# Compressive-memory attention, cross retention and top-1 mixture-of-experts layer in float32

A Trainium2 kernel in raw Bass, and a series of changes to it. Each change is traced through the code, then its result is given.

The kernel runs in phases for attention, retention, gating, experts and a final normalisation, and within a phase cross-engine order is kept by explicit semaphore counts. The attention phase takes B = 32 items through `run_steps`, which peels the first two items, loops over the rest and ends with one draining step; the flag `two` marks the work of step t on item u = t - 1. In each step of the loop the Tensor engine projects, transposes and multiplies, the Scalar and Vector engines empty PSUM, and the Pool engine scales operands in SBUF. `sp` stores `qv_out` to `scratch_qv` in DRAM and loads it back in another layout into one of two `pos_qv` buffers, each with its own `qv_loaded` semaphore that gains 16 per load. `remember` then multiplies the two halves of `pos_qv[q]` into the memory term, which `evac_memory` moves to `lhs`.

## The inputs

The reference program's inputs, by name, type and shape:

~~~text
x: float32 [32, 128, 128]
ctx_1024: float32 [32, 128, 128]
L0_attn_Wq: float32 [128, 1024]
L0_attn_Wk: float32 [128, 1024]
L0_attn_Wv: float32 [128, 1024]
L0_attn_Wo: float32 [1024, 128]
L0_attn_betas: float32 [1, 16, 1, 64]
L0_xattn_Wq: float32 [128, 128]
L0_xattn_Wk: float32 [128, 128]
L0_xattn_Wv: float32 [128, 128]
L0_ffn_Wg: float32 [128, 8]
L0_ffn_bg: float32 [8]
L0_ffn_W1: float32 [8, 128, 512]
L0_ffn_b1: float32 [8, 512]
L0_ffn_W2: float32 [8, 512, 128]
L0_ffn_b2: float32 [8, 128]
~~~

## The kernel

This version passes the check below. Parts that the changes do not touch are left out, as marked.

~~~python
from contextlib import ExitStack
import numpy as np
import concourse.bass as bass
from concourse import mybir
F32 = mybir.dt.float32
F32R = mybir.dt.float32r
U32 = mybir.dt.uint32
ALU = mybir.AluOpType
ACT = mybir.ActivationFunctionType
X = mybir.AxisListType.X
P = 128
B = 32
D = 128
H = 16
SEG = 2
L = 64
DK = 64
C = 16
J = L // H
HF = C * DK
BANK = 512
EPS = 1e-5
SM_SCALE = 1.0 / np.sqrt(DK)
E = 8
HID = 512
FT = HID // P
G = 4
NG = B // G
NT = B + E - 1
def shape_constants():
# ... lines 31 to 49 left out
    def row(values):
        return np.tile(np.asarray(values, np.float32).reshape(1, -1), (P, 1))
# ... lines 52 to 61 left out
CONST_AT = {}
# ... lines 63 to 68 left out
NCONST = _at
def run_steps(eng, step, n, peeled=1):
    for i in range(peeled):
        step(i, 0, True, i > 0)
        step(i, 1, True, True)
    with eng.Fori(peeled, n // 2) as i:
        step(i, 0, True, True)
        step(i, 1, True, True)
    if n % 2:
        step(n // 2, 0, True, True)
    step(n // 2, n % 2, False, True)
def is_step(t, *values):
    return isinstance(t, int) and t in values
def norm_act(act, n, ready, sq_ready):
    act.wait_ge(ready, 3)
    act.activation(n["dev"][:, :], n["var"][:, :], ACT.Sqrt).then_inc(sq_ready, 1)
def norm_dve(dve, stats, n, ready, sq_ready):
    mean, var, rstd, tmp = (n[k][:, :] for k in ("mean", "var", "rstd", "tmp"))
    def col(c):
        return stats[:, :, c:c + 1].rearrange("p b o -> p (b o)")
# ... lines 89 to 93 left out
    dve.tensor_scalar(var, var, 1.0 / D, EPS, ALU.mult, ALU.add)
    dve.scalar_tensor_tensor(rstd, tmp, 0.25, tmp, ALU.mult, ALU.mult).then_inc(ready, 1)
    dve.wait_ge(ready, 2)
    dve.tensor_tensor(var, var, rstd, ALU.add).then_inc(ready, 1)
    dve.wait_ge(sq_ready, 1)
    dve.reciprocal(rstd, n["dev"][:, :]).then_inc(ready, 1)
    dve.wait_ge(ready, 4)
    dve.tensor_tensor(tmp, rstd, rstd, ALU.mult).then_inc(ready, 1)
    dve.wait_ge(ready, 5)
    dve.tensor_tensor(tmp, tmp, var, ALU.mult).then_inc(ready, 1)
    dve.wait_ge(ready, 6)
    dve.tensor_scalar(tmp, tmp, -0.5, 1.5, ALU.mult, ALU.add).then_inc(ready, 1)
    dve.wait_ge(ready, 7)
    dve.tensor_tensor(rstd, rstd, tmp, ALU.mult).then_inc(ready, 1)
    dve.wait_ge(ready, 8)
def attention_phase(nc, consts, const, r_all, stats, x, Wq, Wk, Wv, Wo, betas, scratch_qv, scratch_z):
    with ExitStack() as ctx:
        def sb(name, shape):
            return ctx.enter_context(nc.sbuf_tensor(name, shape, F32))
        def sem(name):
            return ctx.enter_context(nc.semaphore(name))
        def cst(name):
            return const[:, CONST_AT[name][0]:CONST_AT[name][1]]
        w_k, w_q, w_v = (ctx.enter_context(nc.sbuf_tensor(n, [P, 2, HF], F32R)) for n in ("w_k", "w_q", "w_v"))
        w_o = sb("w_o", [P, C // 2, D])
        xT = ctx.enter_context(nc.sbuf_tensor("xT", [P, B + 1, 2, P], F32R))
        x_cur = [ctx.enter_context(nc.sbuf_tensor(f"x_cur{i}", [P, 2, P], F32R)) for i in range(2)]
# ... lines 121 to 127 left out
        zg = sb("zg", [L, 2, DK])
        zg_all = sb("zg_all", [P, H, 2, DK])
        qT = sb("qT", [DK, P, C])
        kT = sb("kT", [DK, P, C])
        s_max = sb("s_max", [P, H])
        s_exp = sb("s_exp", [P, H, L])
        row_sum = sb("row_sum", [P, H])
        row_rec = sb("row_rec", [P, H])
        sq_sum = sb("sq_sum", [P, H])
        sq_rec = sb("sq_rec", [P, H])
        ps = sb("ps", [P, H, 2 * DK])
        psT = sb("psT", [P, H, P])
        pos_qv = [sb(f"pos_qv{i}", [P, H, 2 * DK]) for i in range(2)]
        lhs = sb("lhs", [P, SEG, H, DK])
        attT = sb("attT", [P, C // 2, P])
        raw = [psT[:, 0:HF // P, :], psT[:, HF // P:2 * HF // P, :], attT[:, :, :]]
        banks = [ctx.enter_context(nc.psum_tensor(f"bank{i}", [P, BANK], F32)) for i in range(8)]
        proj_bank, turn_bank, score_bank, mix_bank = banks[0:2], banks[2:4], banks[4:6], banks[6:8]
        qk_bank = turn_bank + score_bank
        XL = 4
        x_loaded = [sem(f"x_loaded{i}") for i in range(XL)]
        ident_loaded, const_loaded = sem("ident_loaded"), sem("const_loaded")
        wk_loaded, wq_loaded, wv_loaded, wo_loaded = (sem(n) for n in ("wk_loaded", "wq_loaded", "wv_loaded", "wo_loaded"))
        beta_loaded = sem("beta_loaded")
        xt_ready, xt_evac, xt_low, w_split = sem("xt_ready"), sem("xt_evac"), sem("xt_low"), sem("w_split")
        tanh_ready, gate_ready = sem("tanh_ready"), sem("gate_ready")
        x_pad, x_staged = sem("x_pad"), sem("x_staged")
        k_proj, q_proj, v_proj = sem("k_proj"), sem("q_proj"), sem("v_proj")
        k_evac, q_evac, v_evac = sem("k_evac"), sem("q_evac"), sem("v_evac")
        exp_cut, sk_ready, sq_ready, k_summed = sem("exp_cut"), sem("sk_ready"), sem("sq_ready"), sem("k_summed")
        zc_ready, z_rec, z_ready = sem("zc_ready"), sem("z_rec"), sem("z_ready")
        stored_qv, stored_z, z_loaded = sem("stored_qv"), sem("stored_z"), sem("z_loaded")
        qv_loaded = [sem(f"qv_loaded{i}") for i in range(2)]
        v_ready = sem("v_ready")
        turned, qT_evac = sem("turned"), sem("qT_evac")
        kT_early, kT_late = sem("kT_early"), sem("kT_late")
        scored, maxed, shifted, exped = sem("scored"), sem("maxed"), sem("shifted"), sem("exped")
        row_summed, row_inv, p_ready = sem("row_summed"), sem("row_inv"), sem("p_ready")
        sq_summed, sq_inv, sqn_ready = sem("sq_summed"), sem("sq_inv"), sem("sqn_ready")
# ... lines 167 to 172 left out
        def _(sp):
# ... lines 174 to 181 left out
            sp.dma_start(const[:, rest], consts[:, rest]).then_inc(const_loaded, 16)
            sp.dma_start(w_o[:, :, :], Wo.rearrange("(c p) m -> p c m", p=P)).then_inc(wo_loaded, 16)
            def step(half, p, one, two):
                if not one:
                    return
                t = 2 * half + p
                sp.wait_ge(v_evac, t + 1)
                sp.wait_ge(sq_ready, t + 1)
                sp.dma_start(scratch_qv[bass.ds(t, 1)].rearrange("o p c e -> (o p) c e"), qv_out[:, :, :]).then_inc(stored_qv, 16)
                sp.wait_ge(stored_qv, 16 * (t + 1))
                for n in range(SEG):
                    src = scratch_qv[bass.ds(t, 1), n * L:(n + 1) * L]
                    sp.dma_start(pos_qv[p][n * L:(n + 1) * L, :, :],
                                 src.rearrange("o (h j) c e -> (o j c) h e", j=J)).then_inc(qv_loaded[p], 16)
                sp.wait_ge(z_ready, t + 1)
                sp.dma_start(scratch_z[bass.ds(t, 1)].rearrange("o h n v -> (o h) n v"), zg[0:L:J, :, :]).then_inc(stored_z, 16)
                if two:
                    sp.wait_ge(mem_evac, 4 * t)
                sp.wait_ge(stored_z, 16 * (t + 1))
                sp.dma_start(zg_all[L:, :, :, :], scratch_z[bass.ds(t, 1)].to_broadcast([L, H, 2, DK])).then_inc(z_loaded, 16)
            run_steps(sp, step, B)
        @block.gpsimd
        def _(pool):
            for j in range(J):
                pool.dma_start(gate[j:L:J, :], betas.rearrange("o h q v -> (o h) (q v)")).then_inc(beta_loaded, 16)
            pool.dma_start(ungate[:, :, :], betas.rearrange("o h q v -> (o q) h v").to_broadcast([P, H, DK])).then_inc(beta_loaded, 16)
            def stage_x(t, p):
                if not is_step(t, 0, 1):
                    pool.wait_ge(v_proj, 2 * (t - 1))
                pool.tensor_copy(x_cur[p][:, :, :], xT[:, bass.ds(t, 1), :, :].rearrange("p o a c -> p (o a) c")).then_inc(x_staged, 1)
            pool.memset(xT[:, B:B + 1, :, :].bitcast(F32), 0.0).then_inc(x_pad, 1)
            pool.wait_ge(x_pad, 1)
            pool.wait_ge(xt_low, B // 4)
            stage_x(0, 0)
            def step(half, p, one, two):
                t = 2 * half + p
                if one:
                    stage_x(t + 1, 1 - p)
                if two:
                    q = 1 - p
                    u = t - 1
                    pool.wait_ge(sq_inv, t)
                    if not is_step(u, 0):
                        pool.wait_ge(ps_turned, 4 * u)
                    pool.tensor_tensor(ps[:, :, DK:], pos_qv[q][:, :, 0:DK],
                                       sq_rec[:, :].unsqueeze(2).to_broadcast([P, H, DK]), ALU.mult).then_inc(sqn_ready, 1)
                    if is_step(u, 0):
                        pool.wait_ge(gate_ready, 2)
                    if not is_step(u, 0):
                        pool.wait_ge(att_ready, 4 * u)
                    pool.wait_ge(sqn_ready, t)
                    for n in range(SEG):
                        s = slice(n * L, (n + 1) * L)
                        pool.tensor_tensor(lhs[0:L, 1 - n, :, :], pos_qv[q][s, :, DK:], ungate[s, :, :], ALU.mult).then_inc(v_ready, 1)
                        pool.wait_ge(v_ready, 2 * u + n + 1)
                if one:
                    for hh in range(2):
                        pool.wait_ge(row_inv, 2 * t + hh + 1)
                        if hh == 0 and not is_step(t, 0):
                            pool.wait_ge(ps_turned, 4 * t)
                        s = slice(8 * hh, 8 * hh + 8)
                        pool.tensor_tensor(ps[:, s, 0:DK], s_exp[:, s, :],
                                           row_rec[:, s].unsqueeze(2).to_broadcast([P, 8, L]), ALU.mult).then_inc(p_ready, 1)
            run_steps(pool, step, B)
        @block.tensor
        def _(pe):
# ... lines 248 to 254 left out
            def attend(w, f):
                n, hh = f // 2, f % 2
                if f == 0:
                    pe.wait_ge(v_ready, 2 * w + 2)
                    pe.wait_ge(psT_evac, 4 * w + 4)
                    pe.wait_ge(mem_evac, 4 * w + 4)
# ... lines 261 to 267 left out
            def output(w):
                pe.wait_ge(att_evac, 4 * w + 4)
                for c in range(C // 2):
                    last = pe.matmul(proj_bank[1][:, 0:D], attT[:, c, :], w_o[:, c, :], start=(c == 0), stop=(c == C // 2 - 1))
                last.then_inc(out_ready, 1)
            def step(half, p, one, two):
# ... lines 274 to 278 left out
                def project(bank, w, hh, done):
                    for i, (a, b) in enumerate(((0, 0), (0, 1), (1, 0))):
                        last = pe.matmul(bank[hh][:, :], x_cur[p][:, a, :], w[:, b, hh * BANK:(hh + 1) * BANK],
                                         start=(i == 0), stop=(i == 2))
                    last.then_inc(done, 1)
                def turn_qk(f):
                    if f >= 2 and not is_step(t, 0):
                        pe.wait_ge(shifted, 2 * t - 3 + f)
                    if f == 0:
                        pe.wait_ge(q_evac, 2 * t + 2)
                    for i in range(4):
                        last = pe.transpose(qk_bank[f][:, i * P:(i + 1) * P], qk_tok[:, 4 * f + i, :], cst("ident"))
                    last.then_inc(turned, 1)
# ... lines 292 to 295 left out
                        pe.wait_ge(qT_evac, 4 * t + f + 1)
                        pe.wait_ge(kT_early, 2 * t + f + 1)
                    else:
                        pe.wait_ge(psT_evac, 4 * u + f - 1)
                    if f == 0:
                        pe.wait_ge(sqn_ready, t)
                    if f % 2 == 0:
                        pe.wait_ge(p_ready, 2 * u + f // 2 + 1)
                    for i in range(4):
                        last = pe.transpose(turn_bank[f % 2][:, i * P:(i + 1) * P], ps[:, 4 * f + i, :], cst("ident"))
                    last.then_inc(ps_turned, 1)
                def remember(f):
                    if f == 0:
                        pe.wait_ge(qv_loaded[q], 32 * (hq + 1))
                        if not is_step(u, 0):
                            pe.wait_ge(att_evac, 4 * u - 1)
                    elif f == 1:
                        if not is_step(u, 0):
                            pe.wait_ge(att_evac, 4 * u)
                    else:
                        pe.wait_ge(mem_evac, 4 * u + f - 1)
                    for i in range(4):
                        for n, k in ((0, P), (1, L)):
                            at = (2 * i + n) * DK
                            last = pe.matmul(mix_bank[f % 2][DK:, at:at + DK], pos_qv[q][0:k, 4 * f + i, 0:DK],
                                             pos_qv[q][0:k, 4 * f + i, DK:], start=True, stop=True)
                    last.then_inc(mem_ready, 1)
                def score(hh):
                    if hh == 0:
                        pe.wait_ge(qT_evac, 4 * t + 4)
                        pe.wait_ge(kT_early, 2 * t + 2)
                        pe.wait_ge(kT_late, 2 * t + 2)
                    for i in range(8):
                        if i == 0:
                            tok = J * 8 * hh
                            pe.matmul(score_bank[hh][:, 0:L], qT[:, tok:tok + 2 * J, :], kT[:, tok:tok + J, :],
                                      start=True, stop=True)
                        for n in range(1 if i == 0 else 0, SEG):
                            tok = n * L + J * (8 * hh + i)
                            last = pe.matmul(score_bank[hh][n * L:(n + 1) * L, i * L:(i + 1) * L],
                                             qT[:, tok:tok + J, :], kT[:, tok:tok + J, :], start=True, stop=True)
                    last.then_inc(scored, 1)
                if one:
                    pe.wait_ge(x_staged, t + 1)
                    if not is_step(t, 0):
                        pe.wait_ge(z_rec, t)
# ... lines 342 to 378 left out
                if one:
# ... lines 380 to 384 left out
                    pe.matmul(proj_bank[0][:, 0:DK], cst("both"), k_sum[:, :], start=True, stop=True)
                    pe.matmul(proj_bank[0][:, DK:2 * DK], cst("first"), k_sum[:, :], start=True, stop=True).then_inc(zc_ready, 1)
                if two:
                    turn_ps(0)
# ... lines 389 to 412 left out
        def _(act):
# ... lines 414 to 416 left out
            def exp_scores(b, hh):
                act.wait_ge(shifted, 2 * b + hh + 1)
                s = slice(8 * hh, 8 * hh + 8)
                act.activation(s_exp[:, s, :], s_exp[:, s, :], ACT.Exp, scale=float(SM_SCALE)).then_inc(exped, 1)
            def evac_att(w, f):
                n, hh = f // 2, f % 2
                act.wait_ge(att_ready, 4 * w + f + 1)
                at = n * L + hh * 32
                src = mix_bank[f % 2][0:DK, :].rearrange("p (t c two) -> p two c t", c=C // 2, two=2)
                for odd in range(2):
                    last = act.activation(attT[odd * DK:(odd + 1) * DK, :, at:at + 32], src[:, odd, :, :], ACT.Copy)
                last.then_inc(att_evac, 1)
            def step(half, p, one, two):
# ... lines 430 to 432 left out
                def evac_qk(slot, hh):
                    proj, evac = ((q_proj, q_evac), (k_proj, k_evac))[slot]
                    bank = (turn_bank, proj_bank)[slot][hh][:, :].rearrange("p (c k) -> p c k", c=8)
                    s = slice(slot * DK, (slot + 1) * DK)
                    c = slice(8 * hh, 8 * hh + 8)
                    act.wait_ge(proj, 2 * t + hh + 1)
                    if hh == 0 and slot == 1 and not is_step(t, 0):
                        act.wait_ge(turned, 4 * t)
                        act.wait_ge(sq_ready, t)
                        act.wait_ge(k_summed, t)
                    act.activation(e_qk[:, c, s], bank, ACT.Exp)
                    act.activation(qk_tok[:, c, s], bank, ACT.Copy).then_inc(evac, 1)
# ... lines 445 to 454 left out
                for hh in range(2):
                    if one:
                        evac_qk(0, hh)
                    if three and hh == 1:
                        evac_att(t - 2, 1)
                for hh in range(2):
                    if one:
                        act.wait_ge(v_proj, 2 * t + hh + 1)
                        if hh == 0 and not is_step(t, 0):
                            act.wait_ge(stored_qv, 16 * t)
                        last = act.activation(qv_out[:, 8 * hh:8 * hh + 8, DK:], proj_bank[hh][:, :].rearrange("p (c k) -> p c k", c=8),
                                              ACT.Copy)
                        if hh == 1:
                            last.then_inc(v_evac, 1)
                    if three:
                        evac_att(t - 2, 2 + hh)
                if is_step(t, 0):
                    act.wait_ge(beta_loaded, 16 * (J + 1))
                    act.activation(gate[:, :], gate[:, :], ACT.Tanh, scale=0.5).then_inc(tanh_ready, 1)
                    act.activation(ungate[:, :, :], ungate[:, :, :], ACT.Tanh, scale=0.5).then_inc(tanh_ready, 1)
                if one:
                    for f in range(4):
                        act.wait_ge(turned, 4 * t + f + 1)
                        if f == 0 and not is_step(t, 0):
                            act.wait_ge(scored, 2 * t)
                        act.activation(qT[:, :, 4 * f:4 * f + 4],
                                       qk_bank[f][0:DK, :].rearrange("p (c s) -> p s c", c=4), ACT.Copy).then_inc(qT_evac, 1)
                        if f >= 2:
                            act.activation(kT[:, :, 4 * f:4 * f + 4],
                                           qk_bank[f][DK:, :].rearrange("p (c s) -> p s c", c=4), ACT.Copy).then_inc(kT_late, 1)
                if two:
                    for f in range(4):
                        act.wait_ge(ps_turned, 4 * u + f + 1)
                        if f == 0 and not is_step(u, 0):
                            act.wait_ge(att_ready, 4 * u)
                        act.activation(psT[:, 4 * f:4 * f + 4, :], turn_bank[f % 2][:, :].rearrange("p (h s) -> p h s", h=4),
# ... lines 491 to 498 left out
        def _(dve):
            def split_w(i):
                w = (w_k, w_q, w_v)[i]
                flat = raw[i].rearrange("p a b -> p (a b)")
                dve.wait_ge((wk_loaded, wq_loaded, wv_loaded)[i], 16)
                dve.tensor_copy(w[:, 0, :], flat).then_inc(w_split, 1)
                dve.wait_ge(w_split, 2 * i + 1)
                dve.tensor_tensor(w[:, 1, :], flat, w[:, 0, :].bitcast(F32), ALU.subtract).then_inc(w_split, 1)
# ... lines 507 to 512 left out
            def residual(b):
                dve.wait_ge(out_ready, b + 1)
                rb = r_all[:, bass.ds(b, 1), :].rearrange("p o d -> p (o d)")
                dve.tensor_tensor(rb, proj_bank[1][:, 0:D], rb, ALU.add).then_inc(res_ready, 1)
                dve.wait_ge(res_ready, b + 1)
                dve.wait_ge(gate_ready, 2)
                dve.bn_stats(stats[:, bass.ds(b, 1), :].rearrange("p o d -> p (o d)"), rb)
            def step(half, p, one, two):
# ... lines 521 to 524 left out
                def evac_k(f):
                    dve.wait_ge(turned, 4 * t + f + 1)
                    if f == 0 and not is_step(t, 0):
                        dve.wait_ge(scored, 2 * t)
                    dve.tensor_copy(kT[:, :, 4 * f:4 * f + 4],
                                    qk_bank[f][DK:, :].rearrange("p (c s) -> p s c", c=4)).then_inc(kT_early, 1)
                def evac_memory(f):
                    dve.wait_ge(mem_ready, 4 * u + f + 1)
                    if f == 0:
                        dve.wait_ge(z_loaded, 16 * t)
                        if not is_step(u, 0):
                            dve.wait_ge(att_ready, 4 * u)
                    s = slice(4 * f, 4 * f + 4)
                    dve.tensor_tensor(lhs[DK:, :, s, :].rearrange("p n h k -> p h n k"),
                                      mix_bank[f % 2][DK:, :].rearrange("p (h n k) -> p h n k", n=SEG, h=4),
                                      zg_all[L:, s, :, :], ALU.mult).then_inc(mem_evac, 1)
                if two:
                    dve.wait_ge(qv_loaded[q], 32 * (hq + 1))
                    if not is_step(u, 0):
                        dve.wait_ge(sqn_ready, u)
                    dve.tensor_reduce(sq_sum[:, :], pos_qv[q][:, :, 0:DK], X, ALU.add).then_inc(sq_summed, 1)
                    dve.wait_ge(sq_summed, t)
                    dve.reciprocal(sq_rec[:, :], sq_sum[:, :]).then_inc(sq_inv, 1)
                if one:
                    dve.wait_ge(k_evac, 2 * t + 2)
                    dve.tensor_scalar(e_qk[:, :, DK:], e_qk[:, :, DK:], 1.0, None, ALU.min).then_inc(exp_cut, 1)
                    dve.wait_ge(exp_cut, 2 * t + 1)
                    dve.scalar_tensor_tensor(e_qk[:, :, DK:], qk_tok[:, :, DK:], 1.0, e_qk[:, :, DK:],
                                             ALU.add, ALU.max).then_inc(sk_ready, 1)
                    dve.wait_ge(sk_ready, t + 1)
# ... lines 555 to 557 left out
                if one:
# ... lines 559 to 563 left out
                    if not is_step(t, 0, 1):
                        dve.wait_ge(v_ready, 2 * t - 2)
                    dve.scalar_tensor_tensor(qv_out[:, :, 0:DK], qk_tok[:, :, 0:DK], 1.0, e_qk[:, :, 0:DK],
                                             ALU.add, ALU.max).then_inc(sq_ready, 1)
# ... lines 568 to 571 left out
                if one:
                    if is_step(t, 0):
                        dve.wait_ge(tanh_ready, 2)
                        dve.tensor_scalar(ungate[:, :, :], ungate[:, :, :], -0.5, 0.5, ALU.mult, ALU.add).then_inc(gate_ready, 1)
                        dve.tensor_scalar(gate[:, :], gate[:, :], 0.5, 0.5, ALU.mult, ALU.add).then_inc(gate_ready, 1)
                        dve.wait_ge(gate_ready, 2)
                    dve.wait_ge(zc_ready, t + 1)
# ... lines 579 to 584 left out
                    dve.tensor_tensor(zg[:, :, :], z[:, :, :], gate[:, :].unsqueeze(1).to_broadcast([L, 2, DK]),
                                      ALU.mult).then_inc(z_ready, 1)
                if two:
                    evac_memory(0)
# ... lines 589 to 610 left out
def retention_phase(nc, const, r_all, stats, ctx_in, Wq, Wk, Wv, preload, sorted_x):
    with ExitStack() as ctx:
        def sb(name, shape):
            return ctx.enter_context(nc.sbuf_tensor(name, shape, F32))
        def sem(name):
            return ctx.enter_context(nc.semaphore(name))
        def cst(name):
            return const[:, CONST_AT[name][0]:CONST_AT[name][1]]
        def four(ap):
            return ap.unsqueeze(1).to_broadcast([P, G, P])
# ... lines 621 to 633 left out
        bank = {n: ctx.enter_context(nc.psum_tensor(f"r_{n}", [P, BANK], F32)) for n in names}
# ... lines 635 to 647 left out
        def _(sp):
# ... lines 649 to 651 left out
            def step(half, p, one, two):
                t = 2 * half + p
                if one:
                    if not is_step(t, 0, 1):
                        sp.wait_ge(cx_turned, t - 1)
                    sp.dma_start(cx[p][:, :, :], ctx_in[bass.ds(G * t, G)].rearrange("b p d -> p b d")).then_inc(cx_loaded[p], 16)
            run_steps(sp, step, NG)
            for target, source in preload:
# ... lines 660 to 664 left out
        def _(pool):
# ... lines 666 to 668 left out
            def step(half, p, one, two):
                t = 2 * half + p
                if one:
                    pool.wait_ge(x1_ready, t + 1)
                    pool.tensor_copy(r_all[:, bass.ds(G * t, G), :], x1[p][:, :, :]).then_inc(x1_kept, 1)
                    pool.wait_ge(scaled, 4 * t + 2)
                    if not is_step(t, 0, 1):
                        pool.wait_ge(scored, t - 1)
                    pool.tensor_tensor(qh[p][:, :, :], q_cos[:, :, :], q_sin[:, :, :], ALU.add).then_inc(qh_ready, 1)
                    pool.wait_ge(scaled, 4 * t + 4)
                    pool.tensor_tensor(kh[p][:, :, :], k_cos[:, :, :], k_sin[:, :, :], ALU.add).then_inc(kh_ready, 1)
            run_steps(pool, step, NG)
        @block.tensor
        def _(pe):
            def step(half, p, one, two):
# ... lines 684 to 708 left out
                if one:
# ... lines 710 to 713 left out
                    for n, (name, w, src) in enumerate((("q", wq, x1T), ("qr", wq_rot, x1T), ("k", wk, cxT), ("kr", wk_rot, cxT))):
# ... lines 715 to 718 left out
                        pe.matmul(bank[name][:, :], w[:, :], src[:, :, :].rearrange("p g t -> p (g t)"),
                                  start=True, stop=True).then_inc(projected, 1)
                    for i in range(G):
                        last = pe.matmul(bank["x1t"][:, i * P:(i + 1) * P], cxT[:, i, :], wv[:, :], start=True, stop=True)
# ... lines 723 to 750 left out
        def _(dve):
            norm_dve(dve, stats, norm, dev_in, dev_out)
            dve.wait_ge(w_loaded, 48)
            for w, rot in ((wq, wq_rot), (wk, wk_rot)):
                pairs = w[:, :].rearrange("p (i two) -> p i two", two=2)
                turned = rot[:, :].rearrange("p (i two) -> p i two", two=2)
                dve.tensor_scalar(turned[:, :, 0:1], pairs[:, :, 1:2], -1.0, None, ALU.mult).then_inc(rot_ready, 1)
                dve.tensor_copy(turned[:, :, 1:2], pairs[:, :, 0:1]).then_inc(rot_ready, 1)
            def residual(w):
                dve.wait_ge(out_done, w + 1)
                dve.wait_ge(x1_kept, w + 1)
                rb = r_all[:, bass.ds(G * w, G), :]
                dve.tensor_tensor(rb, bank["out"][:, :].rearrange("p (g t) -> p g t", g=G), rb, ALU.add).then_inc(r_ready, 1)
                dve.wait_ge(r_ready, w + 1)
                dve.wait_ge(w_loaded, 48)
                for i in range(G):
                    dve.bn_stats(stats[:, bass.ds(G * w + i, 1), :].rearrange("p o d -> p (o d)"),
                                 r_all[:, bass.ds(G * w + i, 1), :].rearrange("p o d -> p (o d)"))
            def step(half, p, one, two):
# ... lines 770 to 782 left out
                if two:
# ... lines 784 to 786 left out
                    dve.tensor_tensor(sc[:, :, :], bank["score"][:, :].rearrange("p (g t) -> p g t", g=G), four(cst("decay")),
                                      ALU.mult).then_inc(decayed, 1)
                if one:
                    for n, (name, table, dst) in enumerate((("q", "qcos", q_cos), ("qr", "qsin", q_sin),
# ... lines 791 to 794 left out
                        dve.tensor_tensor(dst[:, :, :], bank[name][:, :].rearrange("p (g t) -> p g t", g=G), four(cst(table)),
                                          ALU.mult).then_inc(scaled, 1)
            run_steps(dve, step, NG)
            residual(NG - 1)
def gate_phase(nc, const, r_all, x2_row, stats, top, tile_expert, biases, Wg, bg, b1, sorted_x):
    with ExitStack() as ctx:
        def sb(name, shape):
            return ctx.enter_context(nc.sbuf_tensor(name, shape, F32))
        def sem(name):
            return ctx.enter_context(nc.semaphore(name))
        def cst(name):
            return const[:, CONST_AT[name][0]:CONST_AT[name][1]]
# ... lines 807 to 818 left out
        place = ctx.enter_context(nc.sbuf_tensor("place", [P, B], U32))
        b1_bank = ctx.enter_context(nc.psum_tensor("b1_bank", [P, BANK], F32))
        rank_bank = ctx.enter_context(nc.psum_tensor("rank_bank", [P, 2, B, E], F32))
        turn = [ctx.enter_context(nc.psum_tensor(f"g_turn{i}", [P, BANK], F32)) for i in range(2)]
        logit_bank = [ctx.enter_context(nc.psum_tensor(f"g_logit{i}", [P, BANK], F32)) for i in range(2)]
# ... lines 824 to 831 left out
        def _(sp):
            sp.dma_start(wg[:, :], Wg).then_inc(w_loaded, 16)
            sp.dma_start(bg_rep[:, :], bg.rearrange("(o e) -> o e", o=1).to_broadcast([P, E])).then_inc(w_loaded, 16)
            sp.dma_start(b1_rows[:, :], b1.rearrange("e (f p) -> (e f) p", p=P)).then_inc(w_loaded, 16)
        @block.tensor
        def _(pe):
# ... lines 838 to 860 left out
            pe.matmul(rank_bank[:, 0, :, :].rearrange("p b e -> p (b e)"), cst("below"), flat, start=True, stop=True)
            pe.matmul(rank_bank[:, 1, :, :].rearrange("p b e -> p (b e)"), cst("ones"), flat, start=True, stop=True).then_inc(ranked, 1)
        @block.scalar
        def _(act):
            norm_act(act, norm, dev_in, dev_out)
            def step(half, p, one, two):
                t = 2 * half + p
                if one:
                    act.wait_ge(x2_turned, t + 1)
                    if not is_step(t, 0, 1):
                        act.wait_ge(gated, t - 1)
                    act.activation(x2T[p][:, :, :], turn[p][:, :].rearrange("p (g t) -> p g t", g=G), ACT.Copy).then_inc(x2T_evac, 1)
            run_steps(act, step, NG)
            act.wait_ge(done, 2)
            act.activation(ex[:, :, :], logits[:, :, :], ACT.Exp).then_inc(exp_done, 1)
        @block.gpsimd
        def _(pool):
            def step(half, p, one, two):
                t = 2 * half + p
                if one:
                    pool.wait_ge(x2_ready, t + 1)
                    pool.tensor_copy(x2_row[:, bass.ds(G * t, G), 0:D], x2[p][:, :, :]).then_inc(x2_kept, 1)
            run_steps(pool, step, NG)
            pool.tensor_copy(x2_row[:, :, D:].rearrange("p b o -> p (b o)"), cst("token_row")).then_inc(x2_kept, 1)
# ... lines 885 to 891 left out
        def _(dve):
# ... lines 893 to 896 left out
            def add_bias(w, p):
                dve.wait_ge(gated, w + 1)
                dve.tensor_tensor(logits[:, bass.ds(G * w, G), :], logit_bank[p][:, 0:G * E].rearrange("p (g e) -> p g e", e=E),
                                  bg_rep[:, :].unsqueeze(1).to_broadcast([P, G, E]), ALU.add).then_inc(logit_ready, 1)
# ... lines 901 to 915 left out
            def bc(t):
                return t[:, :].unsqueeze(2).to_broadcast([P, B, E])
# ... lines 918 to 926 left out
            dve.wait_ge(done, 4)
            dve.tensor_tensor(ex[:, :, :], ex[:, :, :], bc(inv), ALU.mult).then_inc(done, 1)
            dve.wait_ge(done, 5)
            dve.tensor_reduce(top[:, :], ex[:, :, :], X, ALU.max).then_inc(done, 1)
            dve.wait_ge(done, 6)
            dve.tensor_tensor(hot[:, :, :], ex[:, :, :], bc(top), ALU.is_equal).then_inc(done, 1)
            dve.wait_ge(done, 7)
            dve.tensor_scalar(hot[:, :, :], hot[:, :, :], -float(E), float(E), ALU.mult, ALU.add).then_inc(done, 1)
            dve.wait_ge(done, 8)
            dve.tensor_tensor(hot[:, :, :], hot[:, :, :], iota, ALU.add).then_inc(done, 1)
# ... lines 937 to 960 left out
            dve.tensor_tensor(by_expert[:, :, :], tiles[:, :].unsqueeze(1).to_broadcast([P, E, E]),
                              cst("upto").rearrange("p (e f) -> p e f", f=E), ALU.mult).then_inc(done, 1)
            dve.wait_ge(done, n + 5)
            dve.tensor_reduce(tile_end[:, :], by_expert[:, :, :], X, ALU.add).then_inc(done, 1)
# ... lines 965 to 969 left out
            dve.scalar_tensor_tensor(row_of[:, :, :], tile_start[:, :].unsqueeze(1).to_broadcast([P, B, E]), float(P),
                                     row_of[:, :, :], ALU.mult, ALU.add).then_inc(done, 1)
            dve.wait_ge(done, n + 8)
            dve.tensor_reduce(expert_f[:, :], after[:, :, :], X, ALU.add).then_inc(done, 1)
            dve.wait_ge(done, n + 9)
            dve.tensor_tensor(row_of[:, :, :], row_of[:, :, :], hot[:, :, :], ALU.mult).then_inc(done, 1)
            dve.wait_ge(done, n + 11)
            dve.tensor_reduce(place_f[:, :], row_of[:, :, :], X, ALU.add).then_inc(done, 1)
# ... lines 978 to 980 left out
def expert_phase(nc, const, w1, w2, biases, tile_expert, sorted_x, y_rows):
    with ExitStack() as ctx:
        def sb(name, shape):
            return ctx.enter_context(nc.sbuf_tensor(name, shape, F32))
        def sem(name):
            return ctx.enter_context(nc.semaphore(name))
        def two(name, shape):
            return [sb(f"{name}{i}", shape) for i in range(2)]
        def banks(name):
            return [ctx.enter_context(nc.psum_tensor(f"{name}{i}", [P, BANK], F32)) for i in range(2)]
# ... lines 991 to 995 left out
        row = [ctx.enter_context(nc.sbuf_tensor(f"row{i}", [P, 1], U32)) for i in range(2)]
# ... lines 997 to 1006 left out
        def expert_of(eng, t):
            return eng.value_load(tile_expert[0:1, bass.ds(t, 1)], min_val=0, max_val=E - 1)
        @block.sync
        def _(sp):
            rows = sorted_x.rearrange("(t p) d -> p t d", p=P)
            for i, ready in enumerate(x_loaded):
                a, z = cuts[i], cuts[i + 1]
                sp.dma_start(xs[:, a:z, :], rows[:, a:z, :]).then_inc(ready, 16)
        @block.gpsimd
        def _(pool):
# ... lines 1017 to 1019 left out
            def step(half, p, one, two):
                t = 2 * half + p
                if two:
# ... lines 1023 to 1026 left out
                    if not is_step(t, 1, 2):
                        pool.wait_ge(stored[q], 16 * (half if p == 1 else half - 1))
                    pool.tensor_copy(row[q][:, :], xs[:, bass.ds(u, 1), D:].rearrange("p o d -> p (o d)")).then_inc(row_ready, 1)
                    pool.wait_ge(row_ready, u + 1)
                    pool.wait_ge(y_added, u + 1)
# ... lines 1032 to 1038 left out
        def _(pe):
            def turn(t, p):
                pe.wait_ge(x_staged, t + 1)
                if not is_step(t, 0, 1):
                    pe.wait_ge(xT_evac, t - 1)
                pe.transpose(turn_bank[p][:, 0:P], x_cur[p][:, :], ident).then_inc(turned, 1)
# ... lines 1045 to 1072 left out
        def _(act):
            def stage_x(t, p):
                if not is_step(t, 0, 1):
                    act.wait_ge(turned, t - 1)
                    act.wait_ge(x_loaded[0], 16)
                act.activation(x_cur[p][:, :], xs[:, bass.ds(t, 1), 0:D].rearrange("p o d -> p (o d)"), ACT.Copy).then_inc(x_staged, 1)
            def stage_b(t, p):
                e = expert_of(act, t)
                if not is_step(t, 0, 1):
                    act.wait_ge(y_added, t - 1)
                    act.wait_ge(x_loaded[0], 16)
                act.activation(b_cur[p][:, :], biases[:, bass.ds(e, 1), :].rearrange("p o d -> p (o d)"), ACT.Copy).then_inc(b_staged, 1)
            stage_b(0, 0)
            act.wait_ge(x_loaded[0], 16)
# ... lines 1087 to 1110 left out
        def _(dve):
            def stage_w1(t, p):
                e = expert_of(dve, t)
                if not is_step(t, 0, 1):
                    dve.wait_ge(hid, 2 * (t - 1))
                dve.tensor_copy(w1_cur[p][:, :], w1[:, bass.ds(e, 1), :].rearrange("p o d -> p (o d)")).then_inc(w1_staged, 1)
            def evac(t, p):
                dve.wait_ge(turned, t + 1)
                dve.tensor_copy(xT[p][:, :], turn_bank[p][:, 0:P]).then_inc(xT_evac, 1)
# ... lines 1120 to 1137 left out
def finish_phase(nc, r_all, x2_row, stats, top, y_rows, out):
    with ExitStack() as ctx:
        def sb(name, shape):
            return ctx.enter_context(nc.sbuf_tensor(name, shape, F32))
        def sem(name):
            return ctx.enter_context(nc.semaphore(name))
# ... lines 1144 to 1153 left out
        def normalise(eng, g, done):
            for b in range(G * g, G * g + G):
                last = eng.tensor_scalar(o[:, b, :], r_all[:, b, :], norm["mean"][:, b:b + 1], norm["rstd"][:, b:b + 1],
                                         ALU.subtract, ALU.mult)
            last.then_inc(done, 1)
        @block.sync
        def _(sp):
            for g in range(NG):
                b = G * g
                sp.dma_start(y_tok[:, b:b + G, :], y_rows[b * P:(b + G) * P, :].rearrange("(b p) d -> p b d", p=P)).then_inc(y_loaded[g], 16)
            ready = {o_ready: 0, o_ready_pool: 0}
            for g in range(NG):
                by = o_ready_pool if g in pool_norms else o_ready
                ready[by] += 1
                sp.wait_ge(by, ready[by])
                sp.dma_start(out[G * g:G * g + G].rearrange("b p d -> p b d"), o[:, G * g:G * g + G, :]).then_inc(stored, 16)
            sp.wait_ge(stored, 16 * NG)
        @block.scalar
        def _(act):
            norm_act(act, norm, dev_in, dev_out)
        @block.gpsimd
        def _(pool):
            for n, g in enumerate(pool_adds):
                s = slice(G * g, G * g + G)
                pool.wait_ge(y_loaded[g], 16)
                pool.tensor_tensor(y_tok[:, s, :], y_tok[:, s, :], top[:, s].unsqueeze(2).to_broadcast([P, G, D]), ALU.mult).then_inc(scaled, 1)
                pool.wait_ge(scaled, n + 1)
                pool.tensor_tensor(r_all[:, s, :], y_tok[:, s, :], x2_row[:, s, 0:D], ALU.add).then_inc(added_pool, 1)
            pool.wait_ge(dev_in, 8)
            for g in pool_norms:
                normalise(pool, g, o_ready_pool)
# ... lines 1185 to 1207 left out
def build(nc, x, context, Wq, Wk, Wv, Wo, betas, xWq, xWk, xWv, Wg, bg, W1, b1, W2, b2, consts, out):
    with ExitStack() as ctx:
        const = ctx.enter_context(nc.sbuf_tensor("const", [P, NCONST], F32))
        r_all = ctx.enter_context(nc.sbuf_tensor("r_all", [P, B, D], F32))
        stats = ctx.enter_context(nc.sbuf_tensor("stats", [P, B, 6], F32))
        scratch_qv = nc.dram_tensor("scratch_qv", (B, P, C, 2 * DK), F32, kind="Internal").ap()
        scratch_z = nc.dram_tensor("scratch_z", (B, H, 2, DK), F32, kind="Internal").ap()
        sorted_x = nc.dram_tensor("sorted_x", (NT * P, D + 1), F32, kind="Internal").ap()
        y_rows = nc.dram_tensor("y_rows", ((B + NT) * P, D), F32, kind="Internal").ap()
        attention_phase(nc, consts, const, r_all, stats, x, Wq, Wk, Wv, Wo, betas, scratch_qv, scratch_z)
        w1 = ctx.enter_context(nc.sbuf_tensor("w1", [P, E, HID], F32))
        w2 = ctx.enter_context(nc.sbuf_tensor("w2", [P, E, FT, D], F32))
        biases = ctx.enter_context(nc.sbuf_tensor("biases", [P, E, FT + D], F32))
        top = ctx.enter_context(nc.sbuf_tensor("top", [P, B], F32))
        tile_expert = ctx.enter_context(nc.sbuf_tensor("tile_expert", [P, NT], U32))
# ... lines 1223 to 1226 left out
        x2_row = ctx.enter_context(nc.sbuf_tensor("x2_row", [P, B, D + 1], F32))
# ... lines 1228 to 1230 left out
_NAMES = ["x", "ctx_1024", "L0_attn_Wq", "L0_attn_Wk", "L0_attn_Wv", "L0_attn_Wo", "L0_attn_betas",
          "L0_xattn_Wq", "L0_xattn_Wk", "L0_xattn_Wv", "L0_ffn_Wg", "L0_ffn_bg", "L0_ffn_W1", "L0_ffn_b1",
          "L0_ffn_W2", "L0_ffn_b2"]
def kernel(**inputs):
# ... lines 1235 to 1240 left out
    for name in _NAMES:
        a = _np.ascontiguousarray(inputs[name])
        arrays[f"in_{name}_dram"] = a
        args.append(nc.dram_tensor(f"in_{name}_dram", a.shape, _mybir.dt.from_np(a.dtype), kind="ExternalInput").ap())
    a = shape_constants()
    arrays["in_consts_dram"] = a
    args.append(nc.dram_tensor("in_consts_dram", a.shape, _mybir.dt.from_np(a.dtype), kind="ExternalInput").ap())
    args.append(nc.dram_tensor("out_0_dram", (B, P, D), F32, kind="ExternalOutput").ap())
# ... lines 1249 to 1252 left out
~~~

## The check

Each version is built for the chip and then run in the instruction-level simulator with its race detector on. The run must end, and the outputs must be finite and agree with the reference within bounds. A version can fail by a data race (a PSUM bank conflict among them), a semaphore race, a deadlock, NaN or inf, wrong values, a read of memory that it has not written, or a refusal by the build. The simulator fills memory that was never written with NaN and refuses most reads of bytes that still belong to an earlier tile.

## Change 1, to the kernel above

~~~diff
--- before.py
+++ after.py
@@ -137,7 +137,7 @@
         sq_rec = sb("sq_rec", [P, H])
         ps = sb("ps", [P, H, 2 * DK])
         psT = sb("psT", [P, H, P])
-        pos_qv = [sb(f"pos_qv{i}", [P, H, 2 * DK]) for i in range(2)]
+        pos_qv = [sb(f"pos_qv{i}", [P, H, 3 * DK]) for i in range(2)]
         lhs = sb("lhs", [P, SEG, H, DK])
         attT = sb("attT", [P, C // 2, P])
         raw = [psT[:, 0:HF // P, :], psT[:, HF // P:2 * HF // P, :], attT[:, :, :]]
@@ -151,7 +151,7 @@
         beta_loaded = sem("beta_loaded")
         xt_ready, xt_evac, xt_low, w_split = sem("xt_ready"), sem("xt_evac"), sem("xt_low"), sem("w_split")
         tanh_ready, gate_ready = sem("tanh_ready"), sem("gate_ready")
-        x_pad, x_staged = sem("x_pad"), sem("x_staged")
+        x_pad, x_staged, v_blanked = sem("x_pad"), sem("x_staged"), sem("v_blanked")
         k_proj, q_proj, v_proj = sem("k_proj"), sem("q_proj"), sem("v_proj")
         k_evac, q_evac, v_evac = sem("k_evac"), sem("q_evac"), sem("v_evac")
         exp_cut, sk_ready, sq_ready, k_summed = sem("exp_cut"), sem("sk_ready"), sem("sq_ready"), sem("k_summed")
@@ -191,8 +191,10 @@
                 sp.wait_ge(stored_qv, 16 * (t + 1))
                 for n in range(SEG):
                     src = scratch_qv[bass.ds(t, 1), n * L:(n + 1) * L]
-                    sp.dma_start(pos_qv[p][n * L:(n + 1) * L, :, :],
+                    sp.dma_start(pos_qv[p][n * L:(n + 1) * L, :, 0:2 * DK],
                                  src.rearrange("o (h j) c e -> (o j c) h e", j=J)).then_inc(qv_loaded[p], 16)
+                sp.dma_start(pos_qv[p][0:L, :, 2 * DK:],
+                             scratch_qv[bass.ds(t, 1), 0:L, :, DK:].rearrange("o (h j) c e -> (o j c) h e", j=J)).then_inc(qv_loaded[p], 16)
                 sp.wait_ge(z_ready, t + 1)
                 sp.dma_start(scratch_z[bass.ds(t, 1)].rearrange("o h n v -> (o h) n v"), zg[0:L:J, :, :]).then_inc(stored_z, 16)
                 if two:
@@ -209,6 +211,8 @@
                 if not is_step(t, 0, 1):
                     pool.wait_ge(v_proj, 2 * (t - 1))
                 pool.tensor_copy(x_cur[p][:, :, :], xT[:, bass.ds(t, 1), :, :].rearrange("p o a c -> p (o a) c")).then_inc(x_staged, 1)
+            for i in range(2):
+                pool.memset(pos_qv[i][L:, :, 2 * DK:], 0.0).then_inc(v_blanked, 1)
             pool.memset(xT[:, B:B + 1, :, :].bitcast(F32), 0.0).then_inc(x_pad, 1)
             pool.wait_ge(x_pad, 1)
             pool.wait_ge(xt_low, B // 4)
@@ -232,7 +236,7 @@
                     pool.wait_ge(sqn_ready, t)
                     for n in range(SEG):
                         s = slice(n * L, (n + 1) * L)
-                        pool.tensor_tensor(lhs[0:L, 1 - n, :, :], pos_qv[q][s, :, DK:], ungate[s, :, :], ALU.mult).then_inc(v_ready, 1)
+                        pool.tensor_tensor(lhs[0:L, 1 - n, :, :], pos_qv[q][s, :, DK:2 * DK], ungate[s, :, :], ALU.mult).then_inc(v_ready, 1)
                         pool.wait_ge(v_ready, 2 * u + n + 1)
                 if one:
                     for hh in range(2):
@@ -305,8 +309,10 @@
                         last = pe.transpose(turn_bank[f % 2][:, i * P:(i + 1) * P], ps[:, 4 * f + i, :], cst("ident"))
                     last.then_inc(ps_turned, 1)
                 def remember(f):
+                    if is_step(u, 0) and f == 0:
+                        pe.wait_ge(v_blanked, 2)
                     if f == 0:
-                        pe.wait_ge(qv_loaded[q], 32 * (hq + 1))
+                        pe.wait_ge(qv_loaded[q], 48 * (hq + 1))
                         if not is_step(u, 0):
                             pe.wait_ge(att_evac, 4 * u - 1)
                     elif f == 1:
@@ -315,10 +321,9 @@
                     else:
                         pe.wait_ge(mem_evac, 4 * u + f - 1)
                     for i in range(4):
-                        for n, k in ((0, P), (1, L)):
-                            at = (2 * i + n) * DK
-                            last = pe.matmul(mix_bank[f % 2][DK:, at:at + DK], pos_qv[q][0:k, 4 * f + i, 0:DK],
-                                             pos_qv[q][0:k, 4 * f + i, DK:], start=True, stop=True)
+                        at = 2 * i * DK
+                        last = pe.matmul(mix_bank[f % 2][DK:, at:at + 2 * DK], pos_qv[q][:, 4 * f + i, 0:DK],
+                                         pos_qv[q][:, 4 * f + i, DK:], start=True, stop=True)
                     last.then_inc(mem_ready, 1)
                 def score(hh):
                     if hh == 0:
@@ -539,7 +544,7 @@
                                       mix_bank[f % 2][DK:, :].rearrange("p (h n k) -> p h n k", n=SEG, h=4),
                                       zg_all[L:, s, :, :], ALU.mult).then_inc(mem_evac, 1)
                 if two:
-                    dve.wait_ge(qv_loaded[q], 32 * (hq + 1))
+                    dve.wait_ge(qv_loaded[q], 48 * (hq + 1))
                     if not is_step(u, 0):
                         dve.wait_ge(sqn_ready, u)
                     dve.tensor_reduce(sq_sum[:, :], pos_qv[q][:, :, 0:DK], X, ALU.add).then_inc(sq_summed, 1)
~~~

The change widens `pos_qv` by a third column block, filled with first-segment values above zeroed partitions, so `remember` issues one matmul per head instead of two. Two things are to be checked: whether both halves of that block are written before `remember` first reads them, and whether every wait on `qv_loaded` matches the three loads now issued per item.

The lower half, `pos_qv[p][0:L, :, 2 * DK:]`, comes from the third DMA in `sp`, counted on `qv_loaded[p]`. The upper half comes from two Pool memsets, and `remember` opens its first item with `pe.wait_ge(v_blanked, 2)`. Both halves precede the matmul. Three loads at 16 make 48 per use, and the Tensor and Vector engines both await `48 * (hq + 1)`. The counts match.

The Pool stream remains. Both memsets start at partition L = 64 and cover 64 partitions. The next line, `pool.memset(xT[:, B:B + 1, :, :].bitcast(F32), 0.0)`, covers all 128, with no Pool wait between them. The Q7 cores take 16 partitions each, counted from an instruction's first, so core 0 writes 64-79 for `pos_qv[1]` and core 4 writes 64-79 for `xT`.

The Trainium skill's GPSIMD Engine Reference states that consecutive Pool instructions are no barrier between cores. Core 4 has no share of the earlier memset and can run ahead, so two cores can write the same partitions at once. The two memsets name different bytes, but two cores writing the same 16 partitions at the same time can corrupt data and hang the Pool engine.

Verdict: it fails with a data race.

Result: the version failed with a data race.

~~~text
RaceCondition: Serialization hazard (Pool instruction with Q7 core 0 writing SBUF partitions 64-79 then Pool instruction with Q7 core 4 writing SBUF partitions 64-79): the earlier instruction is Pool instruction #11 and engine Pool is only synchronized with Pool instructions through #4 when the current instruction issues; two Q7 cores both reading, or both writing, the same 16 SBUF partitions at the same time can corrupt data and hang the Pool engine (seen on trn2 hardware). Make the Pool engine wait for the earlier instruction's completion before it issues the current one.
Earlier instruction:
I-170 :  PL Memset out=[dt.float32@pos_qv1_set+196736:[[3072, 64], [192, 16], [1, 64]]] mode=Const constant=0  update:S[v_blanked]++1
Current instruction:
[cut]
~~~

## Change 2, to the kernel above

~~~diff
--- before.py
+++ after.py
@@ -539,7 +539,7 @@
                                       mix_bank[f % 2][DK:, :].rearrange("p (h n k) -> p h n k", n=SEG, h=4),
                                       zg_all[L:, s, :, :], ALU.mult).then_inc(mem_evac, 1)
                 if two:
-                    dve.wait_ge(qv_loaded[q], 32 * (hq + 1))
+                    dve.wait_ge(qv_loaded[q], 48 * (hq + 1))
                     if not is_step(u, 0):
                         dve.wait_ge(sqn_ready, u)
                     dve.tensor_reduce(sq_sum[:, :], pos_qv[q][:, :, 0:DK], X, ALU.add).then_inc(sq_summed, 1)
~~~

The change raises the Vector engine's wait on `qv_loaded[q]`, ahead of the `sq_sum` reduction, from 32 to 48 per use of the buffer. Two things are to be checked: whether the loads queued on `sp` can bring `qv_loaded[q]` to 48 at that point, and whether any further load into `pos_qv[q]` can be issued without progress of the Vector engine.

For each item `sp` issues two loads, one per `n in range(SEG)`, and each adds 16 to `qv_loaded[p]`. One use of a buffer is worth 32. The Vector engine first meets the wait in step t = 1, for item 0 in `pos_qv[0]`, where `hq` is 0 and the awaited count is 48. Item 0 has brought `qv_loaded[0]` to 32. Item 1 loads `pos_qv[1]` and counts on the other semaphore, so the missing 16 must come from the loads of item 2.

Those loads belong to step 2 of `sp`, behind all of its step 1. Step 1 awaits `sp.wait_ge(sq_ready, t + 1)`, which is 2. The Vector engine raises `sq_ready` once per step, in the `if one:` part that writes `qv_out[:, :, 0:DK]`, after the `if two:` part that holds the raised wait. Only step 0 has been through there, so `sq_ready` is 1.

The circle closes: the Vector engine at 32 of 48 needs the loads of item 2, `sp` needs the second `sq_ready` to get there, and that increment stands behind the Vector engine's own wait. Both stop for good.

Verdict: it deadlocks.

Result: the version deadlocked.

~~~text
DeadlockException: Deadlock detected!
simulate(): machine quiescent with 15 timeline(s) still parked — deadlock:
  Core 0: DVE waits for SP, SP waits for DVE.
  The program has branches, so an instruction said to be still to come may never run.
  Core 0: DVE is stuck at I-1557 (TensorReduce, kernel.py:545): qv_loaded0 (Sem135) is 32 and must be >= 48. SP I-102 (DMACopy, kernel.py:194) would a
~~~

## Change 3, to the kernel above

This one passes the check and is taken as given; a later change starts from it.

~~~diff
--- before.py
+++ after.py
@@ -137,7 +137,7 @@
         sq_rec = sb("sq_rec", [P, H])
         ps = sb("ps", [P, H, 2 * DK])
         psT = sb("psT", [P, H, P])
-        pos_qv = [sb(f"pos_qv{i}", [P, H, 2 * DK]) for i in range(2)]
+        pos_qv = [sb(f"pos_qv{i}", [P, H, 3 * DK]) for i in range(2)]
         lhs = sb("lhs", [P, SEG, H, DK])
         attT = sb("attT", [P, C // 2, P])
         raw = [psT[:, 0:HF // P, :], psT[:, HF // P:2 * HF // P, :], attT[:, :, :]]
@@ -151,7 +151,7 @@
         beta_loaded = sem("beta_loaded")
         xt_ready, xt_evac, xt_low, w_split = sem("xt_ready"), sem("xt_evac"), sem("xt_low"), sem("w_split")
         tanh_ready, gate_ready = sem("tanh_ready"), sem("gate_ready")
-        x_pad, x_staged = sem("x_pad"), sem("x_staged")
+        x_pad, x_staged, v_blanked = sem("x_pad"), sem("x_staged"), sem("v_blanked")
         k_proj, q_proj, v_proj = sem("k_proj"), sem("q_proj"), sem("v_proj")
         k_evac, q_evac, v_evac = sem("k_evac"), sem("q_evac"), sem("v_evac")
         exp_cut, sk_ready, sq_ready, k_summed = sem("exp_cut"), sem("sk_ready"), sem("sq_ready"), sem("k_summed")
@@ -191,8 +191,10 @@
                 sp.wait_ge(stored_qv, 16 * (t + 1))
                 for n in range(SEG):
                     src = scratch_qv[bass.ds(t, 1), n * L:(n + 1) * L]
-                    sp.dma_start(pos_qv[p][n * L:(n + 1) * L, :, :],
+                    sp.dma_start(pos_qv[p][n * L:(n + 1) * L, :, 0:2 * DK],
                                  src.rearrange("o (h j) c e -> (o j c) h e", j=J)).then_inc(qv_loaded[p], 16)
+                sp.dma_start(pos_qv[p][0:L, :, 2 * DK:],
+                             scratch_qv[bass.ds(t, 1), 0:L, :, DK:].rearrange("o (h j) c e -> (o j c) h e", j=J)).then_inc(qv_loaded[p], 16)
                 sp.wait_ge(z_ready, t + 1)
                 sp.dma_start(scratch_z[bass.ds(t, 1)].rearrange("o h n v -> (o h) n v"), zg[0:L:J, :, :]).then_inc(stored_z, 16)
                 if two:
@@ -209,6 +211,9 @@
                 if not is_step(t, 0, 1):
                     pool.wait_ge(v_proj, 2 * (t - 1))
                 pool.tensor_copy(x_cur[p][:, :, :], xT[:, bass.ds(t, 1), :, :].rearrange("p o a c -> p (o a) c")).then_inc(x_staged, 1)
+            for i in range(2):
+                pool.memset(pos_qv[i][L:, :, 2 * DK:], 0.0).then_inc(v_blanked, 1)
+            pool.wait_ge(v_blanked, 2)
             pool.memset(xT[:, B:B + 1, :, :].bitcast(F32), 0.0).then_inc(x_pad, 1)
             pool.wait_ge(x_pad, 1)
             pool.wait_ge(xt_low, B // 4)
@@ -232,7 +237,7 @@
                     pool.wait_ge(sqn_ready, t)
                     for n in range(SEG):
                         s = slice(n * L, (n + 1) * L)
-                        pool.tensor_tensor(lhs[0:L, 1 - n, :, :], pos_qv[q][s, :, DK:], ungate[s, :, :], ALU.mult).then_inc(v_ready, 1)
+                        pool.tensor_tensor(lhs[0:L, 1 - n, :, :], pos_qv[q][s, :, DK:2 * DK], ungate[s, :, :], ALU.mult).then_inc(v_ready, 1)
                         pool.wait_ge(v_ready, 2 * u + n + 1)
                 if one:
                     for hh in range(2):
@@ -315,10 +320,9 @@
                     else:
                         pe.wait_ge(mem_evac, 4 * u + f - 1)
                     for i in range(4):
-                        for n, k in ((0, P), (1, L)):
-                            at = (2 * i + n) * DK
-                            last = pe.matmul(mix_bank[f % 2][DK:, at:at + DK], pos_qv[q][0:k, 4 * f + i, 0:DK],
-                                             pos_qv[q][0:k, 4 * f + i, DK:], start=True, stop=True)
+                        at = 2 * i * DK
+                        last = pe.matmul(mix_bank[f % 2][DK:, at:at + 2 * DK], pos_qv[q][:, 4 * f + i, 0:DK],
+                                         pos_qv[q][:, 4 * f + i, DK:], start=True, stop=True)
                     last.then_inc(mem_ready, 1)
                 def score(hh):
                     if hh == 0:
@@ -539,7 +543,7 @@
                                       mix_bank[f % 2][DK:, :].rearrange("p (h n k) -> p h n k", n=SEG, h=4),
                                       zg_all[L:, s, :, :], ALU.mult).then_inc(mem_evac, 1)
                 if two:
-                    dve.wait_ge(qv_loaded[q], 32 * (hq + 1))
+                    dve.wait_ge(qv_loaded[q], 48 * (hq + 1))
                     if not is_step(u, 0):
                         dve.wait_ge(sqn_ready, u)
                     dve.tensor_reduce(sq_sum[:, :], pos_qv[q][:, :, 0:DK], X, ALU.add).then_inc(sq_summed, 1)
~~~

## Change 4, on top of change 3

~~~diff
--- before.py
+++ after.py
@@ -310,8 +310,10 @@
                         last = pe.transpose(turn_bank[f % 2][:, i * P:(i + 1) * P], ps[:, 4 * f + i, :], cst("ident"))
                     last.then_inc(ps_turned, 1)
                 def remember(f):
+                    if is_step(u, 0) and f == 0:
+                        pe.wait_ge(v_blanked, 2)
                     if f == 0:
-                        pe.wait_ge(qv_loaded[q], 32 * (hq + 1))
+                        pe.wait_ge(qv_loaded[q], 48 * (hq + 1))
                         if not is_step(u, 0):
                             pe.wait_ge(att_evac, 4 * u - 1)
                     elif f == 1:
~~~

The change makes `remember` wait for `v_blanked` at 2 before its first item and raises its `qv_loaded[q]` wait from 32 to 48 per use. Two things are to be checked: whether the three loads per item bring `qv_loaded[q]` to exactly the awaited count, and whether `v_blanked` reaches 2 without depending on anything the Tensor engine does after that wait.

For each item `sp` issues two loads in the loop over `n` and a third into `pos_qv[p][0:L, :, 2 * DK:]`, all with `.then_inc(qv_loaded[p], 16)`: 48 per use. The awaited `48 * (hq + 1)` is 48 for a buffer's first item and 96 for its second. The next load into the same buffer is for item u + 2, which `sp` reaches only past step u + 1, where `sp.wait_ge(mem_evac, 4 * t)` asks for 4 * (u + 1). By then all four `remember` groups of item u have been evacuated. No increment of a later item can enter the sum, so the count is met only by three complete loads.

`v_blanked` gains 1 from each of two Pool memsets. Ahead of them the Pool stream holds J + 1 = 5 `betas` DMA issues and no wait, so the count reaches 2 without the Tensor engine. The new wait applies only where `is_step(u, 0) and f == 0`, and 2 covers both buffers. The matmul over all 128 partitions of `pos_qv[q][:, 4 * f + i, DK:]` thus finds rows 0-63 loaded and rows 64-127 of the third block zeroed.

Verdict: it passes the check.

Result: the version passed the check.

## Change 5, on top of change 4

~~~diff
--- before.py
+++ after.py
@@ -545,7 +545,7 @@
                                       mix_bank[f % 2][DK:, :].rearrange("p (h n k) -> p h n k", n=SEG, h=4),
                                       zg_all[L:, s, :, :], ALU.mult).then_inc(mem_evac, 1)
                 if two:
-                    dve.wait_ge(qv_loaded[q], 48 * (hq + 1))
+                    dve.wait_ge(qv_loaded[q], 32 * (hq + 1))
                     if not is_step(u, 0):
                         dve.wait_ge(sqn_ready, u)
                     dve.tensor_reduce(sq_sum[:, :], pos_qv[q][:, :, 0:DK], X, ALU.add).then_inc(sq_summed, 1)
~~~

The change lowers the Vector engine's wait on `qv_loaded[q]`, ahead of the `sq_sum` reduction, from 48 to 32 per use, leaving the wait in `remember` at 48. Two things are to be checked: whether the lower count proves that the columns `0:DK` of `pos_qv[q]` have landed for this item, and whether the Pool engine's later reads of `pos_qv[q]` stay ordered after their loads.

In the version it starts from, `sp` issues three loads per item, each adding 16 to `qv_loaded[p]`. Two of them bring columns `0:2 * DK`, rows 0-63 and rows 64-127; the third brings only `pos_qv[p][0:L, :, 2 * DK:]`. For item 0 the Vector engine now passes at 32 of 48. No wait in `sp` separates the three issues, and the Trainium skill's page on DMA bandwidth and descriptors states that completion is not FIFO per issuing engine. Increments of all three loads together can make 32 while some of rows 64-127 of `0:DK` are still in flight, and the `sq_sum` reduction reads all 128 rows. The wait can be met by different sets of increments, which is a semaphore race.

Later uses are weaker still. The second awaits 64, which is 48 left by the first plus one load; the third awaits 96, already reached by two finished uses.

The Pool engine reads `pos_qv[q]` behind `pool.wait_ge(sq_inv, t)`. That increment follows the Vector engine's reduction and reciprocal, so those reads inherit the same gap. The Vector wait in step 1 is reached first.

Verdict: it fails with a semaphore race.

Result: the version failed with a semaphore race.

~~~text
SemaphoreRace: DVE (I-1509) waits for semaphore $136 qv_loaded0 >= 32, which can be met by SP (I-66) (incremented it to 16), SP (I-67) (incremented it to 32) and also by SP (I-67) (incremented it to 32), SP (I-68) (incremented it to 48): on hardware the wait may pass after either.
~~~
